# A change to a kernel

A Trainium2 kernel in raw Bass. Each change is traced through the code before it is run; then its result is given, and at the end why.

## The inputs

From the reference program:

~~~python
kernel_name = 'mk_gnn_preln_d4_gnn_r8_d6eeb2'
~~~

The reference program's inputs, by name, type and shape:

~~~text
x: float32 [1250, 512]
src: int32 [21250]
dst: int32 [21250]
edge_attr_128: float32 [21250, 128]
edge_weight: float32 [21250]
edge_weight1: float32 [21250, 1]
L0_gnn_W_self: float32 [512, 512]
L0_gnn_W_neigh: float32 [512, 512]
L0_gnn_bias: float32 [512]
L0_gnn_gamma: float32 [512]
L0_gnn_beta: float32 [512]
L1_gnn_W1: float32 [512, 256]
L1_gnn_b1: float32 [256]
L1_gnn_W2: float32 [256, 512]
L1_gnn_b2: float32 [512]
L2_gnn_W1: float32 [512, 640]
L2_gnn_b1: float32 [512]
L2_gnn_W2: float32 [512, 512]
L2_gnn_b2: float32 [512]
L2_gnn_W_ih: float32 [1536, 512]
L2_gnn_W_hh: float32 [1536, 512]
L2_gnn_b_ih: float32 [1536]
L2_gnn_b_hh: float32 [1536]
L2_gnn_gamma: float32 [512]
L2_gnn_beta: float32 [512]
L2_gnn_run_mean: float32 [512]
L2_gnn_run_var: float32 [512]
L3_gnn_W: float32 [512, 512]
L3_gnn_b: float32 [512]
~~~

## The kernel

This version passes the check below. Parts that the changes do not touch are left out, as marked.

~~~python
from contextlib import ExitStack
import numpy as np
import concourse.bass as bass
from concourse import mybir
F32 = mybir.dt.float32
I32 = mybir.dt.int32
F32R = mybir.dt.float32r
BF16 = mybir.dt.bfloat16
ALU = mybir.AluOpType
ACT = mybir.ActivationFunctionType
AX_X = mybir.AxisListType.X
P = 128
N = 1250
E = 21250
D = 512
DH = 256
DE = 128
NT = -(-N // P)
KT = D // P
# ... lines 20 to 24 left out
PAIR = 2 * P
CELLS = NT * NT
CELL_PAIRS = (E + CELLS * (PAIR - 1)) // PAIR
CELL_PAIRS = -(-CELL_PAIRS // 4) * 4
CELL_CHUNKS = 2 * CELL_PAIRS
DST_PAIRS = -(-((E + NT * (PAIR - 1)) // PAIR) // 4) * 4
DST_CHUNKS = 2 * DST_PAIRS
AW = CELLS * P
# ... lines 33 to 42 left out
def build_gnn(nc, x_in, src_in, dst_in, attr_in, w_in, w1_in, w_self, w_neigh, b0, gamma0, beta0,
              w1_1, b1_1, w2_1, b2_1, w1_2, b1_2, w2_2, b2_2, w_ih, w_hh, b_ih, b_hh,
# ... lines 45 to 50 left out
    wt_dram = {n: nc.dram_tensor("wt_" + n, (P, KT * D), F32, kind="Internal").ap() for n in wt_names}
    c_dram = [nc.dram_tensor(f"c{k}", (P, D), F32, kind="Internal").ap() for k in range(3)]
    h0_dram = nc.dram_tensor("h0", (P, NT * D), F32, kind="Internal").ap()
    ys_dram = nc.dram_tensor("ys", (P, NT * D), F32, kind="Internal").ap()
    adj3_dram = nc.dram_tensor("adj3", (P, AW), F32, kind="Internal").ap()
    w1e_dram = nc.dram_tensor("wt_w1e", (P, D), F32, kind="Internal").ap()
    with ExitStack() as ctx:
        def sb(name, shape, dt=F32):
            return ctx.enter_context(nc.sbuf_tensor(name, shape, dt))
        def sem(name):
            return ctx.enter_context(nc.semaphore(name))
# ... lines 62 to 68 left out
        h3 = parts3[:, 0:2 * NT * D].rearrange("p (a s f) -> p a s f", a=2, s=NT)
        a3 = parts3[:, 2 * NT * D:].rearrange("p (b a s d) -> p b a s d", b=2, a=2, s=NT)
        arena = sb("arena", [P, 2 * AW + 3 * NT * D])
        adj = arena[:, 0:2 * AW]
        matrices = arena[:, 0:3 * AW].rearrange("p (m f) -> p m f", m=3)
        nodes = arena[:, 2 * AW:].rearrange("p (a t d) -> p a t d", a=3, t=NT)
        xs = nodes[:, 0]
        h = nodes[:, 1]
        g = arena[:, 2 * AW + 2 * NT * D:]
        ws = sb("ws", [P, 2, KT, D])
# ... lines 79 to 88 left out
        ones = sb("ones", [P, 1])
# ... lines 90 to 94 left out
        deg = sb("deg", [P, 2 * NT])
# ... lines 96 to 99 left out
        places_at = sb("places_at", [1, CELL_PAIRS + DST_PAIRS], I32)
        cell_at = places_at[:, 0:CELL_PAIRS]
        dst_at = places_at[:, CELL_PAIRS:]
        gidx = sb("gidx", [P, GROUP], I32)
        cring = tiles[:, 3, 0:COL * 4].rearrange("p (c w) -> p c w", c=COL)
        pb = [ctx.enter_context(nc.psum_tensor(f"pb{n}", [P, 512], F32)) for n in range(8)]
        adj3 = adj.rearrange("p (m c d) -> p m c d", m=2, c=CELLS)
        wst = g[:, 0:2 * KT * 640].rearrange("p (b k f) -> p b k f", b=2, k=KT)
# ... lines 108 to 115 left out
        assert 2 * SW + B1 * THIRD <= 2 * AW and B2 * J <= B1 * THIRD
        xf = xs.rearrange("p t d -> p (t d)")
# ... lines 118 to 144 left out
        assert GROUP * P + GROUP // 2 * 3 * P <= arena.shape[1] - 3 * AW
        spare = arena[:, 3 * AW:]
# ... lines 147 to 149 left out
        deg_parts = spare[:, 0:2 * NT * P].rearrange("p (m t d) -> p m t d", m=2, t=NT)
        def ohd(k, n):
            return ohd_a[:, k:k + n] if k < 4 else ohd_b[:, k - 4:k - 4 + n]
        hf = h.rearrange("p t d -> p (t d)")
        w2_raw = hf[:, 0:KT * D].rearrange("p (k f) -> p k f", k=KT)
        m_out = hf[:, KT * D:2 * KT * D].rearrange("p (k f) -> p k f", k=KT)
        b2_wide = hf[:, 2 * KT * D:2 * KT * D + D].rearrange("p (k f) -> p k f", k=KT)
        c_out = hf[:, 2 * KT * D + D:2 * KT * D + 2 * D]
        b2_col = vec[:, 0, 0:KT]
        early = adj[:, 0:6 * D].rearrange("p (b f) -> p b f", b=6)
        he, ye = early[:, 0:4], early[:, 4:6]
        agg0 = g[:, 2048:2048 + 2 * D].rearrange("p (b f) -> p b f", b=2)
        aggT0 = g[:, 3072:3072 + 2 * D].rearrange("p (b k n) -> p b k n", b=2, k=KT)
        y0 = g[:, 4096:4096 + 2 * D].rearrange("p (b f) -> p b f", b=2)
        hT = tiles[:, 0:2].rearrange("p b (k n) -> p b k n", k=KT)
        g1 = g[:, 0:NT * DH].rearrange("p (t f) -> p t f", t=NT)
        x1 = g[:, NT * DH:2 * NT * DH].rearrange("p (t f) -> p t f", t=NT)
        a1 = tiles[:, 2, :].rearrange("p (b f) -> p b f", b=2)
        a1T = tiles[:, 3, :].rearrange("p (b k n) -> p b k n", b=2, k=2)
        y1 = tiles[:, 0:2]
        w1_sb = ws[:, 1].rearrange("p k f -> p (k f)")[:, 0:KT * DH].rearrange("p (k f) -> p k f", k=KT)
        w2_sb = ws[:, 1].rearrange("p k f -> p (k f)")[:, KT * DH:KT * DH + 2 * D].rearrange("p (k f) -> p k f", k=2)
        r2 = g.rearrange("p (t f) -> p t f", t=NT)
        gru_w = adj[:, 4 * (D + P):4 * (D + P) + 6 * KT * D].rearrange("p (b k f) -> p b k f", b=6, k=KT)
        acur = [4 * (D + P) + 6 * KT * D]
# ... lines 175 to 186 left out
        h2T = rows[:, 0:2].rearrange("p b (k n) -> p b k n", k=KT)
# ... lines 188 to 195 left out
        adj_part3 = adj[:, at3:at3 + 2 * NT * P].rearrange("p (b s d) -> p b s d", b=2, s=NT)
        b1_v, bx_v, by_v, bz_v, bw_v, cr_v, cz_v, cn_v = (vec2[:, k] for k in range(8))
        sc_v, sh_v = free[:, 0:D], free[:, D:2 * D]
# ... lines 199 to 216 left out
        for_act, act_read = sem("for_act"), sem("act_read")
        for_dve, dve_read = sem("for_dve"), sem("dve_read")
# ... lines 219 to 221 left out
        cells_loaded = sem("cells_loaded")
        e_loaded = [sem(f"e_loaded{k}") for k in range(2)]
        e_ready = sem("e_ready")
        e_scattered = [sem(f"e_scattered{k}") for k in range(COL)]
        x_free = sem("x_free")
# ... lines 227 to 233 stand in the diff
        b2_loaded, b2_ready = sem("b2_loaded"), sem("b2_ready")
        xe_loaded = [sem(f"xe_loaded{k}") for k in range(NT)]
        he_ready = sem("he_ready")
        he_stored = [sem(f"he_stored{k}") for k in range(4)]
        ye_stored = [sem(f"ye_stored{k}") for k in range(2)]
        h0_loaded = [sem(f"h0_loaded{k}") for k in range(2)]
        ys_loaded = [sem(f"ys_loaded{k}") for k in range(2)]
        y_used = sem("y_used")
        high3, low3 = sem("high3"), sem("low3")
        p_loaded, w3_loaded = sem("p_loaded"), sem("w3_loaded")
        h_ready = sem("h_ready")
        w_loaded = sem("w_loaded")
# ... lines 246 to 257 left out
        gate_in, gate_out = sem("gate_in"), sem("gate_out")
# ... lines 259 to 261 left out
                  ("neigh", 0), ("self", 0)]
        PREFIX2_AFTER = 8
        act_jobs = []
        for n, (name, third) in enumerate(blocks):
            act_jobs += [("w", n, k) for k in range(5 if n == 0 else KT)]
# ... lines 267 to 273 stand in the diff
        act_jobs += h1_jobs + [("a1T", t) for t in range(NT)]
        act_jobs += [("h2T", t) for t in range(NT)]
# ... lines 276 to 293 stand in the diff
        ROOT = numbered(root_jobs)
        A_LOW3 = [1] + [NT + 1 + t for t in range(1, NT)]
        wj = {b: A[("w", b, KT - 1 if b else 4)] + 1 for b in range(len(blocks))}
        raw_src = {"w1h": w1_2, "ih0": w_ih, "ih1": w_ih, "ih2": w_ih, "hh0": w_hh, "hh1": w_hh,
                   "hh2": w_hh, "w3": w_3, "self": w_self, "neigh": w_neigh}
        def act_bank(job):
            return pb[A[job] % 4]
        def dve_bank(job):
            return pb[4 + V[job] % 4]
# ... lines 303 to 305 left out
        def store_weights(sp, n):
            sp.wait_ge(act_read, wj[n])
            if n == 0:
                sp.dma_start(w1e_dram, tiles[:, 0]).then_inc(wt_stored[0], 16)
            sp.dma_start(wt_dram[blocks[n][0]], ws[:, n % 2].rearrange("p k f -> p (k f)")).then_inc(wt_stored[n % 2], 16)
        @block.sync
        def _(sp):
# ... lines 313 to 320 left out
            for k in range(KT):
# ... lines 322 to 326 left out
            part = zd // 6
            dz = dst_rows.rearrange("(p c) w -> p (c w)", p=P)
            for k in range(6):
                sp.dma_start(dz[:, k * part:(k + 1) * part], h.rearrange("p t d -> p (t d)")[:, 0:part]).then_inc(zeroed, 16)
            for n, (name, third) in enumerate(blocks):
                if n >= 2:
                    sp.wait_ge(for_act, wj[n - 2])
# ... lines 334 to 342 left out
                if blocks[n - 2][0][0:2] == "ih":
                    gate = blocks[n - 2][1]
                    sp.wait_ge(act_read, A[("c", gate)] + 1)
# ... lines 346 to 352 left out
            for t in range(NT):
                n = P if t + 1 < NT else LAST
                sp.dma_start(xs[0:n, t], x_in[t * P:t * P + n, :]).then_inc(xe_loaded[t], 16)
            for t in range(1, NT + 2):
                if t <= NT:
                    sp.wait_ge(he_ready, t)
                    sp.dma_start(h0_dram[:, (t - 1) * D:t * D], he[:, (t - 1) % 4]).then_inc(he_stored[(t - 1) % 4], 16)
                if t >= 2:
# ... lines 361 to 368 stand in the diff
                         cell_rows.rearrange("(p c) w -> p (c w)", p=P)[:, 0:CELL_CHUNKS * 4]).then_inc(cells_loaded, 16)
            edge_v = attr_in[0:JV * P, :].rearrange("(p j) f -> p j f", j=JV)
# ... lines 371 to 391 stand in the diff
                    sp.wait_ge(adj3_stored[0], 16)
                sp.dma_start(xs[:, t], x_in[t * P:(t + 1) * P, :]).then_inc(loaded, 16)
            sp.dma_start(xs[0:LAST, NT - 1], x_in[(NT - 1) * P:N, :]).then_inc(loaded, 16)
            turns = J // COL
            def edge_turn(i, last):
# ... lines 397 to 412 left out
            sp.wait_ge(for_dve, V[("y0", NT - 1)] + 1)
            sp.dma_start(ws[:, 0].rearrange("p k f -> p (k f)"), wt_dram["w1h"]).then_inc(p_loaded, 16)
            sp.wait_ge(h_ready, NT)
            sp.dma_start(vec[:, 0, 0:DH], b1_1.rearrange("(a f) -> a f", a=1).to_broadcast([P, DH])).then_inc(vec_loaded, 16)
            sp.dma_start(vec[:, 1], b2_1.rearrange("(a f) -> a f", a=1).to_broadcast([P, D])).then_inc(vec_loaded, 16)
            sp.wait_ge(for_dve, V[("a1", NT - 1)] + 1)
            sp.dma_start(b1_v, b1_2.rearrange("(a f) -> a f", a=1).to_broadcast([P, D])).then_inc(b1_loaded, 16)
            for v, row in ((bx_v, b_ih[0:D]), (by_v, b_ih[D:2 * D]), (bz_v, b_ih[2 * D:3 * D]),
                           (bw_v, b_hh[2 * D:3 * D]), (sc_v, gamma2), (sh_v, beta2)):
# ... lines 422 to 425 left out
            sp.wait_ge(h_ready, 2 * NT)
            sp.dma_start(vec[:, 0], b_hh[0:D].rearrange("(a f) -> a f", a=1).to_broadcast([P, D])).then_inc(vec2_loaded, 16)
            sp.dma_start(vec[:, 1], b_hh[D:2 * D].rearrange("(a f) -> a f", a=1).to_broadcast([P, D])).then_inc(vec2_loaded, 16)
            for t in range(NT):
                sp.wait_ge(dve_read, V[("p2", t)] + 1)
# ... lines 431 to 450 left out
            sp.dma_start(ws[:, 1].rearrange("p k f -> p (k f)"), wt_dram["w3"]).then_inc(w3_loaded, 16)
            sp.wait_ge(sums_added, DST_PAIRS)
            def load_adj3(t):
                sp.dma_start(adj_part3[:, t % 2], adj3_dram.rearrange("p (t s d) -> p t s d", t=NT, s=NT)[:, t]
                             ).then_inc(adj3_loaded[t % 2], 16)
            load_adj3(0)
            load_adj3(1)
            for t in range(2, NT):
                sp.wait_ge(low3, A_LOW3[t - 2])
                load_adj3(t)
            for t in range(NT):
                n = P if t + 1 < NT else LAST
                sp.wait_ge(x_done, t + 1)
                sp.dma_start(out[t * P:t * P + n, :], xs[0:n, t]).then_inc(stored, 16)
            sp.wait_ge(stored, 16 * NT)
        @block.gpsimd
        def _(pool):
# ... lines 468 to 488 left out
            nc.gpsimd.memset(ones[:], 1.0).then_inc(const_ready, 1)
            pool.wait_ge(zeroed, 16 * 7)
            pool.wait_ge(b2_loaded, 16 * KT)
            passed()
            nc.gpsimd.tensor_copy(b2_wide, b2_col.unsqueeze(2).to_broadcast([P, KT, P])).then_inc(b2_ready, 1)
            def cell_turn(i):
                for q in range(2):
                    c = slice(4 * q, 4 * q + 4)
# ... lines 497 to 506 left out
            for part in range(3):
                pool.wait_ge(order_ready[0], part + 1)
                first = part * (THIRD // COL)
                if part == 0:
                    cell_turn(0)
                    first = 1
                with pool.Fori(first, (part + 1) * (THIRD // COL)) as i:
                    cell_turn(i)
            pool.wait_ge(cells_loaded, 16)
            def weights_turn(i):
                for q in range(4):
# ... lines 518 to 520 left out
                    nc.gpsimd.tensor_tensor(hot[:, :, 1:3], hot[:, :, 0:1].to_broadcast([P, 2, 2, P]),
                                            cellm[:, bass.ds(GROUP * i + 2 * q, 2), 2:4].unsqueeze(3).to_broadcast([P, 2, 2, P]),
                                            ALU.mult).then_inc(weighted, 1)
# ... lines 524 to 529 left out
            def edge_turn(i, last):
                for q in range(2):
                    c = slice(4 * q, 4 * q + 4)
# ... lines 533 to 548 left out
            pool.wait_ge(h_ready, 2 * NT)
# ... lines 550 to 567 left out
        def _(act):
            def copy_job(job, dst, src=None):
                act.wait_ge(for_act, A[job] + 1)
                b = act_bank(job)
                nc.scalar.copy(dst, b[:, 0:src] if src else b[:]).then_inc(act_read, 1)
            for n in range(len(blocks)):
# ... lines 574 to 576 left out
                elif m >= 0:
                    act.wait_ge(for_act, A[("c", blocks[m][1])] + 1)
                for k in range(KT):
                    copy_job(("w", n, k), ws[:, n % 2, k])
                if n == 0:
                    copy_job(("w", 0, 4), tiles[:, 0])
                if blocks[n][0][0:2] == "ih":
# ... lines 584 to 586 left out
                    for k in range(KT):
                        copy_job(("m", gate, k), m_out[:, k])
                    copy_job(("c", gate), c_out)
            def flat(t4):
                return t4.rearrange("p k n -> p (k n)")
            def one_hot_sources():
                def turn(i):
                    for q in range(4):
                        at_least(act, block_done, 4 * i + q - 3)
                        for k in (2 * q, 2 * q + 1):
                            ins = nc.scalar.activation(ohs[:, k], iota1[:], ACT.Abs,
                                                       bias=cellm[:, bass.ds(GROUP * i + k, 1), 0:1].rearrange("p a w -> p (a w)"))
                        ins.then_inc(src_distance, 1)
# ... lines 600 to 605 left out
            def root(job, ap):
                act.wait_ge(square_ready, ROOT[job] + 1)
# ... lines 608 to 611 left out
            for t in range(NT):
                if t >= 2:
                    act.wait_ge(for_dve, V[("ys", t - 2)] + 1)
                copy_job(("hsT", t), flat(hT[:, t % 2]))
                if t + 2 < NT:
                    root(("he", t + 2), one_rstd[:])
# ... lines 618 to 638 stand in the diff
                    root(("y0", NT - 1), one_rstd[:])
                if n == 9:
                    root(("h1", NT - 1), rstd[:, NT - 1:NT])
                if kind == "g1":
                    act.wait_ge(for_act, A[("g1", t)] + 1)
                    nc.scalar.activation(g1[:, t], act_bank(("g1", t))[:, 0:DH], ACT.Copy,
                                         scale=dinv[:, t:t + 1]).then_inc(act_read, 1)
                else:
# ... lines 647 to 656 stand in the diff
            act.wait_ge(for_dve, V[("a1", NT - 1)] + 1)
            for t in range(NT):
                if t >= 2:
                    act.wait_ge(for_dve, V[("p2", t - 2)] + 1)
                copy_job(("h2T", t), flat(h2T[:, t % 2]))
# ... lines 662 to 665 left out
            def turned_copy(c, k):
                act.wait_ge(turned, c + 1)
                at_least(act, edge_mm, c - 3)
                nc.scalar.copy(erowT[:, k % 4], pb[k % 2][:, 0:P]).then_inc(turned_read, 1)
# ... lines 670 to 693 left out
                turn(i, False)
            turn(DST_CHUNKS // GROUP - 1, True)
            root("bn", vec[:, 1])
            def copies(t):
                if t >= 2:
# ... lines 699 to 704 stand in the diff
                    copies(t + 1)
# ... lines 706 to 731 stand in the diff
                at_least(pe, act_read, A[job] - 3)
                return act_bank(job)
            def to_dve(job):
                at_least(pe, dve_read, V[job] - 3)
                return dve_bank(job)
            def turn_tile(job, tile):
                b = to_act(job)
                k = tile.shape[-1] // P
                for q in range(k):
                    ins = nc.tensor.transpose(b[:, q * P:(q + 1) * P], tile[:, q * P:(q + 1) * P], ident[:])
                ins.then_inc(for_act, 1)
            def sort_products(job, cols):
                b = to_dve(job)
                nc.tensor.matmul(b[:, 0:cols], tri, ptot[:, 0:cols], start=True, stop=True)
                nc.tensor.matmul(b[:, 128:128 + cols], onesq, ptot[:, 0:cols], start=True, stop=True).then_inc(for_dve, 1)
            def linear(job, parts, wide):
                b, done = (to_dve(job), for_dve) if job in V else (to_act(job), for_act)
                n = sum(x.shape[1] for x, _ in parts)
                m = 0
                for x, w in parts:
                    for k in range(x.shape[1]):
                        ins = nc.tensor.matmul(b[:, 0:wide], x[:, k], w[:, k], start=m == 0, stop=m == n - 1)
                        m += 1
                ins.then_inc(done, 1)
            def turn_weights(n):
                pe.wait_ge(raw_loaded[n % 2], 16 * (n // 2 + 1))
                for k in range(5 if n == 0 else KT):
                    b = to_act(("w", n, k))
                    f = (k * P) % 640
                    for o in range(KT):
                        ins = nc.tensor.transpose(b[:, o * P:(o + 1) * P], wst[:, n % 2, o, f:f + P], ident[:])
                    ins.then_inc(for_act, 1)
            pe.wait_ge(const_ready, 10)
            pe.wait_ge(totals_ready, 1)
            sort_products("prefix1", B1)
            for n in range(len(blocks)):
                turn_weights(n)
                if n == PREFIX2_AFTER:
                    pe.wait_ge(totals_ready, 2)
                    sort_products("prefix2", B2)
                if blocks[n][0][0:2] == "ih":
# ... lines 773 to 775 left out
                    pe.wait_ge(act_read, wj[n])
                    for k in range(KT + 1):
                        job = ("m", gate, k) if k < KT else ("c", gate)
                        b = to_act(job)
                        for o in range(KT):
                            left = w2_raw[:, o, k * P:(k + 1) * P] if k < KT else b2_wide[:, o]
                            ins = nc.tensor.matmul(b[:], left, ws[:, n % 2, o], start=o == 0, stop=o == KT - 1)
                        ins.then_inc(for_act, 1)
            pe.wait_ge(sorted_all, 1)
            b = to_dve("tables")
            nc.tensor.matmul(b[0:1, 0:P], tabf[:, 0:1], ident[:], start=True, stop=True)
            nc.tensor.matmul(b[0:1, P:2 * P], tabf[:, 1:2], ident[:], start=True, stop=True)
            nc.tensor.matmul(b[0:1, 2 * P:3 * P], tabf[:, 2:3], ident[:], start=True, stop=True).then_inc(for_dve, 1)
            def build_blocks():
                def turn(i):
                    for q in range(4):
                        n = 4 * i + q
                        at_least(pe, block_added, n - 3)
                        pe.wait_ge(src_hot, n + 1)
                        pe.wait_ge(weighted, n + 1)
                        for k in range(2):
                            ins = nc.tensor.matmul(pb[q][:, 0:3 * P], ohs[:, 2 * q + k],
                                                   ohd(2 * q + k, 1).rearrange("p a m d -> p (a m d)"), start=k == 0, stop=k == 1)
                        ins.then_inc(block_done, 1)
                turn(0)
                with pe.Fori(1, CELL_PAIRS // 4) as i:
                    turn(i)
            pe.wait_ge(he_ready, 1)
            turn_tile(("hsT", 0), he[:, 0])
            for t in range(NT):
                if t + 1 < NT:
                    pe.wait_ge(he_ready, t + 2)
                    turn_tile(("hsT", t + 1), he[:, (t + 1) % 4])
# ... lines 809 to 836 stand in the diff
            for t in range(NT):
                pe.wait_ge(h_ready, t + 1)
                turn_tile(("h1T", t), h[:, t])
                if t:
                    pe.wait_ge(act_read, A[("h1T", t - 1)] + 1)
                    linear(("g1", t - 1), [(hT[:, (t - 1) % 2], w1_sb)], DH)
            pe.wait_ge(act_read, A[("h1T", NT - 1)] + 1)
            linear(("g1", NT - 1), [(hT[:, (NT - 1) % 2], w1_sb)], DH)
            pe.wait_ge(act_read, A[("g1", NT - 1)] + 1)
            for t in range(NT):
# ... lines 847 to 857 stand in the diff
            for t in range(NT):
                pe.wait_ge(h_ready, NT + t + 1)
                turn_tile(("h2T", t), h[:, t])
                if t:
                    pe.wait_ge(act_read, A[("h2T", t - 1)] + 1)
                    linear(("p2", t - 1), [(h2T[:, (t - 1) % 2], ws[:, 0])], D)
            pe.wait_ge(act_read, A[("h2T", NT - 1)] + 1)
            linear(("p2", NT - 1), [(h2T[:, (NT - 1) % 2], ws[:, 0])], D)
            pe.wait_ge(w1e_loaded, 16)
            pe.wait_ge(dve_read, V[("p2", NT - 1)] + 1)
# ... lines 868 to 906 left out
            def blocks4(tile):
                return tile.rearrange("p (k n) -> p k n", k=KT)
# ... lines 909 to 912 left out
            for t in range(NT):
                if t + 1 < NT:
                    turns2(t + 1)
                pe.wait_ge(act_read, A[("hgT", t)] + 1)
# ... lines 917 to 922 left out
            def sum_neighbours3(t):
                b = to_dve(("agg3", t))
                pe.wait_ge(low3, A_LOW3[t])
                for k in range(NT):
                    if t == 0:
                        pe.wait_ge(low3, k + 2)
                    for left, right in ((0, 0), (0, 1), (1, 0)):
# ... lines 930 to 941 stand in the diff
        def _(dve):
            chain = [0]
            def link(ins):
                chain[0] += 1
                ins.then_inc(step, 1)
                dve.wait_ge(step, chain[0])
# ... lines 948 to 956 left out
            link(vstt(cell_f, dt_f, float(NT), st_f, ALU.mult, ALU.add))
# ... lines 958 to 960 left out
            link(vts(pay1[:, :, 0], st_f, 1.0, -1.0, ALU.add, ALU.mult))
# ... lines 962 to 967 left out
            link(vts(pay2[:, :, 1], dt_f, 1.0, -1.0, ALU.add, ALU.mult))
            def places(buckets, bucket_of, chunks, job, idx, tab_cols, width, ready):
# ... lines 970 to 977 left out
                vtt(ptot[:, 1:buckets], pcum[:, 1:buckets], pcum[:, 0:buckets - 1],
                    ALU.subtract).then_inc(totals_ready, 1)
                b = dve_bank(job)
                dve.wait_ge(for_dve, V[job] + 1)
# ... lines 982 to 987 left out
                link(vtt(offs[:, 0:buckets], endp[:, 0:buckets], nsup[:, 0:buckets], ALU.subtract))
                link(vts(offs[:, 0:buckets], offs[:, 0:buckets], float(PAIR), None, ALU.mult))
                link(nc.vector.memset(offs[:, buckets - 1:buckets], float(chunks * P)))
                link(vtt(offs[:, 0:buckets], offs[:, 0:buckets], b[:, 0:buckets], ALU.add))
                link(vtt(offs[:, 0:buckets], offs[:, 0:buckets], pcum[:, 0:buckets], ALU.subtract))
                link(vtt(offs[:, 0:buckets], offs[:, 0:buckets], ptot[:, 0:buckets], ALU.add))
                ins = vts(offs[:, 0:buckets], offs[:, 0:buckets], -1.0, None, ALU.add)
                ins.then_inc(dve_read, 1)
                dve.wait_ge(dve_read, V[job] + 1)
                for lo in range(0, J, width):
                    c = slice(lo, lo + width)
                    part = sel[:, 0:buckets * width].rearrange("p (b j) -> p b j", b=buckets)
                    for q in range(buckets):
                        ins = vstt(part[:, q], csb[:, q, c], offs[:, q:q + 1], ohb[:, q, c], ALU.add, ALU.mult)
                    link(ins)
                    link(nc.vector.tensor_reduce(sum_a[:, c], part.rearrange("p b j -> p j b"), AX_X, ALU.add))
# ... lines 1004 to 1008 left out
                    link(vstt(sum_a[:, c], sum_a[:, c], float(chunks + SPARE), sum_b[:, c], ALU.mult, ALU.add))
# ... lines 1010 to 1013 left out
            places(B1, cell_b, CELL_CHUNKS, "prefix1", idx1, [0, 1], THIRD, order_ready[0])
            link(vts(tabf[:, 0:2], tabf[:, 0:2], float(CELLS - 1), float(P), ALU.min, ALU.mult))
            places(B2, dt_b, DST_CHUNKS, "prefix2", idx2, [2], J, order_ready[1])
            vts(tabf[:, 2:3], tabf[:, 2:3], float(NT - 1), float(D), ALU.min, ALU.mult).then_inc(sorted_all, 1)
            nc.vector.memset(xs[:, NT - 1], 0.0).then_inc(x_free, 1)
            nc.vector.memset(adj[:, 6 * D:], 0.0)
            b = dve_bank("tables")
            dve.wait_ge(for_dve, V["tables"] + 1)
            link(nc.vector.tensor_copy(cell_at, b[0:1, 0:CELL_PAIRS]))
            nc.vector.tensor_copy(dst_at, b[0:1, 2 * P:2 * P + DST_PAIRS]).then_inc(dve_read, 1)
            dve.wait_ge(dve_read, V["tables"] + 1)
            def inverse_root(job, ap, square):
                square.then_inc(square_ready, 1)
                dve.wait_ge(root_ready, ROOT[job] + 1)
                link(nc.vector.reciprocal(ap, ap))
            def layernorm(job, dst, src):
                link(nc.vector.bn_stats(stats[:], src))
                link(nc.vector.bn_aggr(one_mv[:], stats[:]))
                inverse_root(job, one_rstd[:], vts(one_rstd[:], one_mv[:, 1:2], LN_EPS, None, ALU.add))
                link(vts(dst, src, one_mv[:, 0:1], one_rstd[:], ALU.subtract, ALU.mult))
            def relu_norm(job, first, end):
                inverse_root(job, rstd[:, first:end], vts(rstd[:, first:end], mv[:, first:end, 1], LN_EPS, None, ALU.add))
                for t in range(first, end):
                    link(vts(h[:, t], xs[:, t], mv[:, t, 0:1], rstd[:, t:t + 1], ALU.subtract, ALU.mult))
                    vts(h[:, t], h[:, t], 0.0, None, ALU.max).then_inc(h_ready, 1)
            def read(job, emit):
                dve.wait_ge(for_dve, V[job] + 1)
                emit(dve_bank(job)).then_inc(dve_read, 1)
                dve.wait_ge(dve_read, V[job] + 1)
            dve.wait_ge(vec_loaded, 48)
            def norm0(t):
                if t >= 4:
                    dve.wait_ge(he_stored[t % 4], 16 * (t // 4))
                    dve.wait_ge(for_act, A[("hsT", t - 4)] + 1)
                dve.wait_ge(xe_loaded[t], 16)
                layernorm(("he", t), he[:, t % 4], xs[:, t])
# ... lines 1050 to 1052 left out
            for t in range(NT):
# ... lines 1054 to 1057 left out
                read(("ys", t), lambda b: vtt(ye[:, t % 2], b[:], vec[:, 0], ALU.add))
            dve.wait_ge(for_act, A[("hsT", NT - 1)] + 1)
            dve.wait_ge(m_stored, 16 * 6)
            for k in range(4):
                dve.wait_ge(he_stored[k], 16 * ((NT + 3 - k) // 4))
# ... lines 1063 to 1065 left out
            link(nc.vector.memset(arena[:, 2 * AW:3 * AW], 0.0))
# ... lines 1067 to 1071 left out
            def add_block(i, q):
# ... lines 1073 to 1075 left out
                at_least(dve, block_added, n)
                cell = matrices[:, :, bass.ds(at, P)]
                vtt(cell, pb[q][:, 0:3 * P].rearrange("p (m d) -> p m d", m=3), cell, ALU.add).then_inc(block_added, 1)
# ... lines 1079 to 1085 left out
            turns = CELL_PAIRS // 4
# ... lines 1087 to 1091 left out
            turn(turns - 1, True)
            dve.wait_ge(block_added, CELL_PAIRS)
            for m in range(2):
                for t in range(NT):
                    ins = nc.vector.tensor_reduce(deg_parts[:, m, t], adj3[:, m, t * NT:(t + 1) * NT].rearrange("p s d -> p d s"),
                                                  AX_X, ALU.add)
# ... lines 1098 to 1120 stand in the diff
                read(("y0", t), lambda b: vtt(y, b[:], y, ALU.add))
                layernorm(("y0", t), y, y)
                link(vtt(y, y, vec[:, 1], ALU.mult))
                link(vtt(y, y, vec[:, 2], ALU.add))
                if t == 0:
                    dve.wait_ge(loaded, 16 * NT)
                chain[0] += 1
                vtt(xs[:, t], xs[:, t], y, ALU.add).then_inc(step, 1)
                dve.wait_ge(step, chain[0])
                dve.sem_inc(y_used, 1)
                link(nc.vector.bn_stats(stats[:], xs[:, t]))
# ... lines 1132 to 1134 left out
            for t in range(NT):
                x = x1[:, t]
                read(("x1", t), lambda b: vtt(x, b[:, 0:DH], g1[:, t], ALU.add))
                link(vstt(x, x, dinv[:, t:t + 1], vec[:, 0, 0:DH], ALU.mult, ALU.add))
                vts(x, x, 0.0, dinv[:, t:t + 1], ALU.max, ALU.mult).then_inc(x1_ready, 1)
            dve.wait_ge(x1_ready, NT)
            def sum1(t):
                if t >= 2:
# ... lines 1143 to 1151 stand in the diff
                inverse_root(("n1", t), one_rstd[:], vts(one_rstd[:], one_rstd[:], 1e-24, None, ALU.max))
                link(vstt(xs[:, t], y, one_rstd[:], xs[:, t], ALU.mult, ALU.add))
                layernorm(("h2", t), h[:, t], xs[:, t])
                vts(h[:, t], h[:, t], 0.0, None, ALU.max).then_inc(h_ready, 1)
            dve.wait_ge(b1_loaded, 16)
            for t in range(NT):
                if t >= 2:
                    dve.wait_ge(p_stored[t % 2], 16 * (t // 2))
                read(("p2", t), lambda b: vtt(tiles[:, 2 + t % 2], b[:], b1_v, ALU.add))
# ... lines 1161 to 1168 left out
            def low(i, k):
                dve.wait_ge(high_ready, GROUP * i + k + 1)
                vstt(low_part[:, k % 4], rows[:, k], 0.0, high[:, k % 4].bitcast(F32), ALU.max, ALU.subtract).then_inc(msg_ready, 1)
# ... lines 1172 to 1193 left out
            turn(turns - 1, False, True)
            add_sums(turns - 1, 3)
            dve.wait_ge(vec2_loaded, 16 * 13)
            inverse_root("bn", vec[:, 1], vts(vec[:, 1], vec[:, 1], BN_EPS, None, ALU.add))
            link(vtt(sc_v, sc_v, vec[:, 1], ALU.mult))
# ... lines 1199 to 1204 stand in the diff
                for gate, name, c_v, b_v in ((r, "r", cr_v, bx_v), (z, "z", cz_v, by_v)):
                    read((name, t), lambda b: vstt(gate, c_v, count, b[:], ALU.mult, ALU.add))
                    vtt(gate, gate, b_v, ALU.add).then_inc(gate_in, 1)
# ... lines 1208 to 1224 stand in the diff
            def sum3(t):
# ... lines 1226 to 1245 stand in the diff
        "L0_gnn_bias", "L0_gnn_gamma", "L0_gnn_beta", "L1_gnn_W1", "L1_gnn_b1", "L1_gnn_W2", "L1_gnn_b2",
        "L2_gnn_W1", "L2_gnn_b1", "L2_gnn_W2", "L2_gnn_b2", "L2_gnn_W_ih", "L2_gnn_W_hh", "L2_gnn_b_ih",
        "L2_gnn_b_hh", "L2_gnn_gamma", "L2_gnn_beta", "L2_gnn_run_mean", "L2_gnn_run_var", "L3_gnn_W", "L3_gnn_b"]
def kernel(**inputs):
    import numpy as _np
    import concourse.bacc as _bacc
# ... lines 1252 to 1263 left out
~~~

## The check

Each version is built for the chip and then run in the instruction-level simulator with its race detector on. The run must end, and the outputs must be finite and agree with the reference within bounds. A version can fail by a data race, a semaphore race, a deadlock, NaN or inf, wrong values, a read of memory that it has not written, or a refusal by the build. The simulator fills memory that was never written with NaN and refuses most reads of bytes that still belong to an earlier tile. The race detector takes semaphore waits and drains, with what follows from them, as order. Queue order serves between TensorE's matmuls and transposes, except in the row-tile case below; on another engine it does not order a compute instruction's write after an earlier compute instruction's read, whatever the distance. It also counts as data races, when nothing orders them, two engines on one PSUM bank and 32-partition quadrant, reads included; two matmuls from different row tiles of one tiling mode into one bank and quadrant; and two Pool instructions in which different Q7 cores both read or both write the same 16 partitions, the cores being counted from each operand's start partition. A wait on an engine's compute instruction covers its earlier compute instructions. Most reads of SBUF or PSUM bytes last written under another tensor's name are refused, padding included.

## Change 1, to the kernel above

~~~diff
--- before.py
+++ after.py
@@ -227,7 +227,7 @@
         src_distance, src_hot = sem("src_distance"), sem("src_hot")
         dst_hot, weighted = sem("dst_hot"), sem("weighted")
         block_done, block_added = sem("block_done"), sem("block_added")
-        adj3_stored = [sem(f"adj3_stored{k}") for k in range(3)]
+        adj3_stored = [sem(f"adj3_stored{k}") for k in range(4)]
         adj3_loaded = [sem(f"adj3_loaded{k}") for k in range(2)]
         deg_ready = sem("deg_ready")
         w2_loaded, m_stored = sem("w2_loaded"), sem("m_stored")
@@ -267,7 +267,7 @@
             if name[0:2] == "ih":
                 act_jobs += [("m", third, k) for k in range(KT)] + [("c", third)]
         act_jobs += [("hsT", t) for t in range(NT)]
-        act_jobs += [("agg0T", t) for t in range(NT)]
+        act_jobs += ["deg"] + [("agg0T", t) for t in range(NT)]
         h1_jobs = [("h1T", 0)]
         for t in range(NT):
             h1_jobs += ([("h1T", t + 1)] if t + 1 < NT else []) + [("g1", t)]
@@ -276,18 +276,18 @@
         act_jobs += [(kind, t) for t in range(NT) for kind in ("r2T", "hgT")]
         act_jobs += [("agg3T", t) for t in range(NT)]
         A = numbered(act_jobs)
-        dve_jobs = ["prefix1", "prefix2", "tables"] + [("ys", t) for t in range(NT)] + ["deg", ("agg0", 0)]
-        for t in range(NT):
-            dve_jobs += ([("agg0", t + 1)] if t + 1 < NT else []) + [("y0", t)]
-        dve_jobs += [("x1", t) for t in range(NT)] + [("a1", 0)]
-        for t in range(NT):
-            dve_jobs += ([("a1", t + 1)] if t + 1 < NT else []) + [("y1", t)]
+        dve_jobs = ["prefix1", "prefix2", "tables"] + [("ys", t) for t in range(NT)]
+        def sums_then(a, y):
+            order = [(a, 0), (a, 1)]
+            for t in range(NT):
+                order += ([(a, t + 2)] if t + 2 < NT else []) + [(y, t)]
+            return order
+        dve_jobs += sums_then("agg0", "y0")
+        dve_jobs += [("x1", t) for t in range(NT)] + sums_then("a1", "y1")
         dve_jobs += [("p2", t) for t in range(NT)]
         for t in range(NT):
             dve_jobs += [("r", t), ("z", t), ("hn", t), ("in", t)]
-        dve_jobs += [("agg3", 0)]
-        for t in range(NT):
-            dve_jobs += ([("agg3", t + 1)] if t + 1 < NT else []) + [("y3", t)]
+        dve_jobs += sums_then("agg3", "y3")
         V = numbered(dve_jobs)
         root_jobs = [("he", t) for t in range(NT)] + ["dinv"] + [("y0", t) for t in range(NT - 1)] + ["h1", ("y0", NT - 1), ("h1", NT - 1)]
         root_jobs += [(kind, t) for t in range(NT) for kind in ("n1", "h2")] + ["bn"] + [("h3", t) for t in range(NT)]
@@ -361,8 +361,9 @@
                     sp.wait_ge(dve_read, V[("ys", t - 2)] + 1)
                     sp.dma_start(ys_dram[:, (t - 2) * D:(t - 1) * D], ye[:, t % 2]).then_inc(ye_stored[t % 2], 16)
             sp.wait_ge(for_dve, V[("ys", NT - 1)] + 1)
-            sp.dma_start(w1_sb, w1_1.rearrange("(k p) f -> p k f", p=P)).then_inc(w_loaded, 16)
-            sp.dma_start(w2_sb, w2_1.rearrange("(k p) f -> p k f", p=P)).then_inc(w_loaded, 16)
+            for k in range(4):
+                sp.wait_ge(he_stored[k], 16 * ((NT + 3 - k) // 4))
+            sp.dma_start(ws[:, 1].rearrange("p k f -> p (k f)"), h0_dram[:, 0:KT * D]).then_inc(h0_loaded[0], 16)
             for k in range(COL):
                 sp.wait_ge(c_scattered[k], 16 * (J // COL))
             sp.dma_start(cellm[:].rearrange("p c w -> p (c w)"),
@@ -371,21 +372,18 @@
             for q in range(2):
                 sp.dma_start(ering[:, 4 * q:4 * q + 4, 0:DE], edge_v[:, 4 * q:4 * q + 4, :]).then_inc(e_loaded[q], 16)
             sp.wait_ge(block_added, CELL_PAIRS)
-            edges3 = [0, NT * D, 2 * NT * D, AW]
+            edges3 = [0, NT * D, (NT + KT) * D, 2 * NT * D, AW]
             def store3(k):
                 part3 = slice(edges3[k], edges3[k + 1])
                 sp.dma_start(adj3_dram[:, part3], matrices[:, 2, part3]).then_inc(adj3_stored[k], 16)
+            store3(2)
+            sp.wait_ge(adj3_stored[2], 16)
+            sp.dma_start(hf[:, KT * D:], h0_dram[:, KT * D:]).then_inc(h0_loaded[1], 16)
+            store3(3)
             store3(1)
-            for k in range(4):
-                sp.wait_ge(he_stored[k], 16 * ((NT + 3 - k) // 4))
+            store3(0)
             for k in range(2):
                 sp.wait_ge(ye_stored[k], 16 * (NT // 2))
-            sp.wait_ge(adj3_stored[1], 16)
-            for k in range(2):
-                part = slice(k * NT * D // 2, (k + 1) * NT * D // 2)
-                sp.dma_start(hf[:, part], h0_dram[:, part]).then_inc(h0_loaded[k], 16)
-            store3(2)
-            store3(0)
             sp.wait_ge(x_free, 2)
             for t in range(NT - 1):
                 if t == 0:
@@ -618,21 +616,28 @@
             act.wait_ge(cells_loaded, 16)
             act.wait_ge(for_act, wj[len(blocks) - 1])
             one_hot_sources()
+            copy_job("deg", deg[:], 2 * NT)
             root("dinv", dinv[:])
             def load_ys(t):
                 nc.scalar.dma_start(y0[:, t % 2], ys_dram[:, t * D:(t + 1) * D]).then_inc(ys_loaded[t % 2], 16)
-            act.wait_ge(dve_read, V["deg"] + 1)
             load_ys(0)
             load_ys(1)
-            for t in range(NT):
+            def turned0(t):
                 if t >= 2:
                     act.wait_ge(for_dve, V[("y0", t - 2)] + 1)
                 copy_job(("agg0T", t), flat(aggT0[:, t % 2]))
+            turned0(0)
+            for t in range(NT):
+                if t + 1 < NT:
+                    turned0(t + 1)
                 if t < NT - 1:
                     root(("y0", t), one_rstd[:])
                 if 1 <= t < NT - 1:
                     act.wait_ge(y_used, t)
                     load_ys(t + 1)
+            act.wait_ge(for_dve, V[("agg0", NT - 1)] + 1)
+            nc.scalar.dma_start(w1_sb, w1_1.rearrange("(k p) f -> p k f", p=P)).then_inc(w_loaded, 16)
+            nc.scalar.dma_start(w2_sb, w2_1.rearrange("(k p) f -> p k f", p=P)).then_inc(w_loaded, 16)
             root("h1", rstd[:, 0:NT - 1])
             for n, (kind, t) in enumerate(h1_jobs):
                 if n == 5:
@@ -647,10 +652,14 @@
                     if t >= 2:
                         act.wait_ge(for_act, A[("g1", t - 2)] + 1)
                     copy_job(("h1T", t), flat(hT[:, t % 2]))
-            for t in range(NT):
+            def turned1(t):
                 if t >= 2:
                     act.wait_ge(for_dve, V[("y1", t - 2)] + 1)
                 copy_job(("a1T", t), flat(a1T[:, t % 2]), DH)
+            turned1(0)
+            for t in range(NT):
+                if t + 1 < NT:
+                    turned1(t + 1)
                 if t < NT - 1:
                     root(("n1", t), one_rstd[:])
                     root(("h2", t), one_rstd[:])
@@ -699,6 +708,14 @@
                     act.wait_ge(for_dve, V[("in", t - 2)] + 1)
                 copy_job(("r2T", t), r2T[t % 2])
                 copy_job(("hgT", t), hgT[t % 2])
+            def high_matrix(t):
+                act.wait_ge(adj3_loaded[t % 2], 16 * (t // 2 + 1))
+                if t >= 2:
+                    act.wait_ge(for_dve, V[("agg3", t - 2)] + 1)
+                nc.scalar.copy(a3[:, t % 2, 0], adj_part3[:, t % 2]).then_inc(high3, 1)
+            def high_rows(k):
+                act.wait_ge(h_ready, 2 * NT + k + 1)
+                nc.scalar.copy(h3[:, 0, k], h[:, k]).then_inc(high3, 1)
             copies(0)
             for t in range(NT):
                 if t + 1 < NT:
@@ -706,26 +723,28 @@
                 for k in range(2):
                     act.wait_ge(gate_in, 3 * t + k + 1)
                     nc.scalar.activation(gates[:, k], gates[:, k], ACT.Sigmoid).then_inc(gate_out, 1)
+                if t == NT - 1:
+                    act.wait_ge(for_dve, V[("in", t)] + 1)
+                    high_matrix(0)
                 act.wait_ge(gate_in, 3 * t + 3)
                 nc.scalar.activation(gates[:, 2], gates[:, 2], ACT.Tanh).then_inc(gate_out, 1)
+                if t == NT - 1:
+                    for k in range(KT):
+                        high_rows(k)
                 root(("h3", t), one_rstd[:])
-            def high_matrix(t):
-                act.wait_ge(adj3_loaded[t % 2], 16 * (t // 2 + 1))
-                if t >= 2:
-                    act.wait_ge(for_dve, V[("agg3", t - 2)] + 1)
-                nc.scalar.copy(a3[:, t % 2, 0], adj_part3[:, t % 2]).then_inc(high3, 1)
-            act.wait_ge(for_dve, V[("in", NT - 1)] + 1)
-            act.wait_ge(h_ready, 3 * NT)
-            high_matrix(0)
-            for k in range(NT):
-                nc.scalar.copy(h3[:, 0, k], h[:, k]).then_inc(high3, 1)
+            for k in range(KT, NT):
+                high_rows(k)
             high_matrix(1)
-            for t in range(NT):
-                if t + 2 < NT:
-                    high_matrix(t + 2)
+            high_matrix(2)
+            def turned3(t):
                 if t >= 2:
                     act.wait_ge(for_dve, V[("y3", t - 2)] + 1)
                 copy_job(("agg3T", t), flat(hT[:, t % 2]))
+            turned3(0)
+            for t in range(NT - 1):
+                if t + 3 < NT:
+                    high_matrix(t + 3)
+                turned3(t + 1)
         @block.tensor
         def _(pe):
             def to_act(job):
@@ -809,28 +828,44 @@
                 pe.wait_ge(act_read, A[("hsT", t)] + 1)
                 linear(("ys", t), [(hT[:, t % 2], ws[:, 1])], D)
             build_blocks()
-            pe.wait_ge(deg_ready, 1)
-            b = to_dve("deg")
-            for m in range(2):
-                for t in range(NT):
-                    ins = nc.tensor.matmul(b[:, m * NT + t:m * NT + t + 1], deg_parts[:, m, t], ones[:], start=True, stop=True)
-            ins.then_inc(for_dve, 1)
             def matrix(m, t):
                 return adj3[:, m, t * NT:(t + 1) * NT]
             def sum_neighbours(job, blocks_of, rows_of, wide):
                 b = to_dve(job)
                 for s in range(NT):
-                    if job == ("agg0", 0) and s % (NT // 2) == 0:
-                        pe.wait_ge(h0_loaded[s // (NT // 2)], 16)
                     ins = nc.tensor.matmul(b[:, 0:wide], blocks_of[:, s], rows_of[:, s, 0:wide],
                                            start=s == 0, stop=s == NT - 1)
                 ins.then_inc(for_dve, 1)
-            sum_neighbours(("agg0", 0), matrix(0, 0), h, D)
-            for t in range(NT):
-                if t + 1 < NT:
-                    sum_neighbours(("agg0", t + 1), matrix(0, t + 1), h, D)
+            def sum0(t, tiles_of):
+                b = to_dve(("agg0", t))
+                for s in tiles_of:
+                    ins = nc.tensor.matmul(b[:], matrix(0, t)[:, s], ws[:, 1, s] if s < KT else h[:, s],
+                                           start=s == 0, stop=s == NT - 1)
+                if tiles_of[-1] == NT - 1:
+                    ins.then_inc(for_dve, 1)
+            pe.wait_ge(block_added, CELL_PAIRS)
+            pe.wait_ge(h0_loaded[0], 16)
+            for t in range(3):
+                sum0(t, range(KT))
+            pe.wait_ge(h0_loaded[1], 16)
+            sum0(0, range(KT, NT))
+            sum0(1, range(KT, NT))
+            pe.wait_ge(deg_ready, 1)
+            b = to_act("deg")
+            for m in range(2):
+                for t in range(NT):
+                    ins = nc.tensor.matmul(b[:, m * NT + t:m * NT + t + 1], deg_parts[:, m, t], ones[:], start=True, stop=True)
+            ins.then_inc(for_act, 1)
+            def turn0(t):
                 pe.wait_ge(dve_read, V[("agg0", t)] + 1)
                 turn_tile(("agg0T", t), agg0[:, t % 2])
+            for t in range(NT):
+                if t + 2 < NT:
+                    sum0(t + 2, range(KT, NT) if t == 0 else range(NT))
+                if t == 0:
+                    turn0(0)
+                if t + 1 < NT:
+                    turn0(t + 1)
                 pe.wait_ge(act_read, A[("agg0T", t)] + 1)
                 linear(("y0", t), [(aggT0[:, t % 2], ws[:, 0])], D)
             pe.wait_ge(w_loaded, 32)
@@ -847,11 +882,16 @@
                 sum_neighbours(("x1", t), matrix(1, t), g1, DH)
             pe.wait_ge(x1_ready, NT)
             sum_neighbours(("a1", 0), matrix(1, 0), x1, DH)
-            for t in range(NT):
-                if t + 1 < NT:
-                    sum_neighbours(("a1", t + 1), matrix(1, t + 1), x1, DH)
+            sum_neighbours(("a1", 1), matrix(1, 1), x1, DH)
+            def turn1(t):
                 pe.wait_ge(dve_read, V[("a1", t)] + 1)
                 turn_tile(("a1T", t), a1[:, t % 2])
+            turn1(0)
+            for t in range(NT):
+                if t + 2 < NT:
+                    sum_neighbours(("a1", t + 2), matrix(1, t + 2), x1, DH)
+                if t + 1 < NT:
+                    turn1(t + 1)
                 pe.wait_ge(act_read, A[("a1T", t)] + 1)
                 linear(("y1", t), [(a1T[:, t % 2], w2_sb)], D)
             pe.wait_ge(p_loaded, 16)
@@ -930,12 +970,17 @@
                         ins = nc.tensor.matmul(b[:], a3[:, t % 2, left, k], h3[:, right, k], start=k == 0 and left + right == 0,
                                                stop=k == NT - 1 and left == 1)
                 ins.then_inc(for_dve, 1)
-            sum_neighbours3(0)
-            for t in range(NT):
-                if t + 1 < NT:
-                    sum_neighbours3(t + 1)
+            def turn3(t):
                 pe.wait_ge(dve_read, V[("agg3", t)] + 1)
                 turn_tile(("agg3T", t), tiles[:, 2 + t % 2])
+            sum_neighbours3(0)
+            sum_neighbours3(1)
+            turn3(0)
+            for t in range(NT):
+                if t + 2 < NT:
+                    sum_neighbours3(t + 2)
+                if t + 1 < NT:
+                    turn3(t + 1)
                 pe.wait_ge(act_read, A[("agg3T", t)] + 1)
                 linear(("y3", t), [(hT[:, t % 2], ws[:, 1])], D)
         @block.vector
@@ -1098,23 +1143,25 @@
             ins.then_inc(deg_ready, 1)
             dve.wait_ge(adj3_stored[0], 16)
             nc.vector.memset(xs[:, NT - 1], 0.0).then_inc(x_free, 1)
-            read("deg", lambda b: nc.vector.tensor_copy(deg[:], b[:, 0:2 * NT]))
+            dve.wait_ge(act_read, A["deg"] + 1)
             link(vts(invc[:], deg[:, 0:NT], 1.0, None, ALU.max))
             link(nc.vector.reciprocal(invc[:], invc[:]))
             link(vts(dmask[:], deg[:, NT:2 * NT], 1.0, None, ALU.add))
             inverse_root("dinv", dinv[:], vts(dinv[:], dmask[:], 2.0 ** -116, None, ALU.max))
             link(vts(dmask[:], dmask[:], 0.0, None, ALU.is_gt))
             link(vtt(dinv[:], dinv[:], dmask[:], ALU.mult))
-            dve.wait_ge(adj3_stored[2], 16)
+            dve.wait_ge(adj3_stored[3], 16)
             def mean0(t):
                 if t >= 2:
                     dve.wait_ge(for_act, A[("agg0T", t - 2)] + 1)
                 read(("agg0", t), lambda b: vts(agg0[:, t % 2], b[:], invc[:, t:t + 1], None, ALU.mult))
             mean0(0)
-            for t in range(NT):
-                if t + 1 < NT:
-                    mean0(t + 1)
-                else:
+            mean0(1)
+            for t in range(NT):
+                if t + 2 < NT:
+                    mean0(t + 2)
+                if t == NT - 1:
+                    dve.wait_ge(adj3_stored[1], 16)
                     relu_norm("h1", 0, NT - 1)
                 y = y0[:, t % 2]
                 dve.wait_ge(ys_loaded[t % 2], 16 * (t // 2 + 1))
@@ -1143,9 +1190,10 @@
                     dve.wait_ge(for_act, A[("a1T", t - 2)] + 1)
                 read(("a1", t), lambda b: vtt(a1[:, t % 2], b[:, 0:DH], x1[:, t], ALU.add))
             sum1(0)
-            for t in range(NT):
-                if t + 1 < NT:
-                    sum1(t + 1)
+            sum1(1)
+            for t in range(NT):
+                if t + 2 < NT:
+                    sum1(t + 2)
                 y = y1[:, t % 2]
                 read(("y1", t), lambda b: vstt(y, b[:], dinv[:, t:t + 1], vec[:, 1], ALU.mult, ALU.add))
                 link(nc.vector.tensor_tensor_reduce(h[:, t], y, y, 1.0, 0.0, ALU.mult, ALU.add, one_rstd[:]))
@@ -1199,6 +1247,12 @@
             link(vtt(vec[:, 0], vec[:, 0], sc_v, ALU.mult))
             link(vtt(sh_v, sh_v, vec[:, 0], ALU.subtract))
             dve.wait_ge(sums_added, DST_PAIRS)
+            def low_matrix(t):
+                dve.wait_ge(high3, A_LOW3[t])
+                vtt(a3[:, t % 2, 1], adj_part3[:, t % 2], a3[:, t % 2, 0].bitcast(F32), ALU.subtract).then_inc(low3, 1)
+            def low_rows(k):
+                dve.wait_ge(high3, k + 2)
+                vtt(h3[:, 1, k], h[:, k], h3[:, 0, k].bitcast(F32), ALU.subtract).then_inc(low3, 1)
             for t in range(NT):
                 r, z, n, m = (gates[:, k] for k in range(4))
                 count = deg[:, t:t + 1]
@@ -1208,17 +1262,25 @@
                 read(("hn", t), lambda b: vtt(n, b[:], bw_v, ALU.add))
                 dve.wait_ge(gate_out, 3 * t + 1)
                 link(vtt(n, n, r, ALU.mult))
+                dve.wait_ge(gate_out, 3 * t + 2)
+                link(vtt(z, z, sc_v, ALU.mult))
+                factor, rest = r, xs[:, t]
+                link(vtt(factor, sc_v, z, ALU.subtract))
+                link(vtt(z, z, h[:, t], ALU.mult))
+                link(vtt(z, z, h[:, t], ALU.add))
+                link(vtt(z, z, sh_v, ALU.add))
+                link(vtt(rest, rest, z, ALU.add))
                 read(("in", t), lambda b: vstt(m, cn_v, count, b[:], ALU.mult, ALU.add))
                 link(vtt(m, m, bz_v, ALU.add))
                 vtt(n, n, m, ALU.add).then_inc(gate_in, 1)
-                link(vtt(xs[:, t], xs[:, t], h[:, t], ALU.add))
+                if t == NT - 1:
+                    low_matrix(0)
                 dve.wait_ge(gate_out, 3 * t + 3)
-                link(vtt(m, h[:, t], n, ALU.subtract))
-                link(vtt(m, m, z, ALU.mult))
-                link(vtt(m, m, n, ALU.add))
-                link(vtt(m, m, sc_v, ALU.mult))
-                link(vtt(m, m, sh_v, ALU.add))
-                link(vtt(xs[:, t], xs[:, t], m, ALU.add))
+                link(vtt(n, n, factor, ALU.mult))
+                link(vtt(xs[:, t], xs[:, t], n, ALU.add))
+                if t == NT - 1:
+                    for k in range(KT):
+                        low_rows(k)
                 layernorm(("h3", t), h[:, t], xs[:, t])
                 vts(h[:, t], h[:, t], 0.0, None, ALU.max).then_inc(h_ready, 1)
             dve.wait_ge(vec_loaded, 96)
@@ -1226,20 +1288,17 @@
                 if t >= 2:
                     dve.wait_ge(for_act, A[("agg3T", t - 2)] + 1)
                 read(("agg3", t), lambda b: nc.vector.tensor_copy(tiles[:, 2 + t % 2], b[:]))
-            def low_matrix(t):
-                dve.wait_ge(high3, A_LOW3[t])
-                vtt(a3[:, t % 2, 1], adj_part3[:, t % 2], a3[:, t % 2, 0].bitcast(F32), ALU.subtract).then_inc(low3, 1)
-            low_matrix(0)
-            for k in range(NT):
-                dve.wait_ge(high3, k + 2)
-                vtt(h3[:, 1, k], h[:, k], h3[:, 0, k].bitcast(F32), ALU.subtract).then_inc(low3, 1)
+            for k in range(KT, NT):
+                low_rows(k)
             low_matrix(1)
             sum3(0)
-            for t in range(NT):
+            low_matrix(2)
+            sum3(1)
+            for t in range(NT):
+                if t + 3 < NT:
+                    low_matrix(t + 3)
                 if t + 2 < NT:
-                    low_matrix(t + 2)
-                if t + 1 < NT:
-                    sum3(t + 1)
+                    sum3(t + 2)
                 read(("y3", t), lambda b: vtt(xs[:, t], b[:], xs[:, t], ALU.add))
                 vtt(xs[:, t], xs[:, t], vec[:, 2], ALU.add).then_inc(x_done, 1)
 _INS = ["x", "src", "dst", "edge_attr_128", "edge_weight", "edge_weight1", "L0_gnn_W_self", "L0_gnn_W_neigh",
~~~

### Trace

1. Hunks in order.
- Semaphores: `adj3_stored` goes from three to four.
- Jobs: "deg" moves from V (banks pb[4..7]) to A (banks pb[0..3]). `sums_then` gives a0, a1, a2, y0, a3, y1, and so on.
- SP: `h0_dram[:, 0:KT*D]` goes to `ws[:, 1]` and the rest to `hf[:, KT*D:]`. The third matrix is stored in four parts, in the order 2, 3, 1, 0. The `ye_stored` waits now stand after all of the stores.
- ACT: it copies deg, runs one transpose ahead, loads w1 and w2, and starts layer 3 splitting inside GRU tile 9.
- PE: partial sums for agg0 tiles 0..2 stay open. Sums run two ahead and turns one ahead.
- DVE: means and sums run two ahead, the gate algebra is reordered, and low parts are interleaved.

2. Geometry. NT=10, KT=4, AW=12800. Matrix 2 is arena 25600..38400. It covers xs (25600..30720), h (30720..35840) and g[0:2560]. `edges3` = [0, 5120, 7168, 10240, 12800]. Part 0 is xs, part 1 is h[0:2048], part 2 is h[2048:5120], and part 3 is g[0:2560]. SP waits `adj3_stored[2]` before the load into h[2048:], so that overwrite is ordered.

3. Do other overwrites of matrix 2 still wait? agg0 starts at g[2048], and DVE waits `adj3_stored[3]`. relu_norm writes h[0:2048], and DVE waits `adj3_stored[1]` first. xs is written after `adj3_stored[0]`. The later `load_adj3` follows h_ready waits on SP, so parts 1 and 3 precede it through DVE.

4. Is `ws[:, 1]` free? SP waits for_dve for ys 9, its last matmul use. The he_stored waits (48, 48, 32, 32) match the ten stores, so h0_dram has landed. PE waits `h0_loaded[0]`, then reads `ws[:, 1, s]` for s<4. The slot is reloaded by ACT only after for_dve for agg0 9.

5. Does ACT read ys_dram before it is stored? In the old code, SP's ye_stored waits preceded store3(0), and that fed DVE and then ACT. Now store3(0) is issued before them, so that path is gone. ACT still reaches `load_ys(0)` only after `root("dinv")`, which waits for DVE. DVE zeroed adj before the block sums. `ye` is adj[4D:6D], and the printed memset clears only from 6D. The clearing of 0:6D and any ye_stored wait are in left-out lines 1063-1065. Zeroing `ye` needs those stores finished, so an order must exist there in the passing code; the line itself is unseen.

6. Open groups. Let a0=V 13, a1=14, a2=15, y0=16, a3=17. PE begins three groups with start=True in three different banks, and nothing else writes those banks before their stop. The Trainium skill says a first matmul clears bits over its own bank, so the partial sums survive. for_dve rises as a0, a1, a2, y0, matching V. a3 needs a0 read (17-4=13), and y0 tile 1 (18) needs a1 read. For t from 2 to 7, a(t+2) needs a(t) and y(t) needs y(t-2). All of these reads happen earlier in DVE's order. The last sum, a9, is at t=7, followed by y7, y8, y9 in both lists.

7. deg. PE waits deg_ready, uses an ACT bank, and DVE finished reading pb[0..3] at block_added CELL_PAIRS. ACT copies 20 columns, and DVE waits act_read A["deg"]+1. deg_parts is g[2560:5120], overlapping agg0, aggT0 and y0. DVE's mean0 follows the deg copy, and ACT's load_ys and turned0 follow its own for_act wait. The matmul reads are therefore over.

8. agg0 ring. At t=0 DVE mean0(2) waits agg0T 0, and PE issues turn0(0) after sum0(2), which does not need mean0(2). At t=1 turn0(2) needs mean0(2), which is done. ACT's turned0(2) waits y0 tile 0, done. root y0 t follows turned0(t+1), which PE issues before linear y0 t. At t=9 DVE asks for root h1, and ACT is past its loop with agg0 9 long summed. No cycle is formed.

9. a1/y1 follows the same pattern. a1 slot t%2 is rewritten after a1T t-2, and a1T slot after y1 t-2. The t=0, t=5 and t=9 trips close without a cycle. Root order n1, h2 is unchanged.

10. Gate algebra. The old value is xs + h + sc(n + z(h-n)) + sh. The new one is xs + (sc·z·h + h + sh) + n(sc - sc·z), which is equal. r is overwritten as `factor` after n·r, which is linked. z is read only after gate_out 3t+2, and tanh after 3t+3. Values hold.

11. Counts for layer 3. high3: matrix 0 gives 1, rows 0..9 give 2..11, matrix 1 gives 12, matrix 2 gives 13. A_LOW3 is [1, 12, 13, ...], so it matches. low3 goes 1, 2..11, 12, 13. ACT's high_matrix(0) comes before the last tanh, and DVE's low_matrix(0) comes after gate_in 30, so neither blocks the other. high_rows(k) waits h_ready 21+k, which is tile k's third normalisation.

12. Could high_matrix(2) lock? It waits agg3 0, and PE needs low3 up to 11, which DVE gives with no more from ACT than rows. It also needs adj3_loaded[0] at 32, and SP needs low3 1. high_matrix(3) waits agg3 1, which PE issues before turn3(0). At t=0 PE's sum 2 needs low3 13, which DVE raises before sum3(1). A middle trip: high 6 waits agg3 4, summed at PE t=2. The last is high 9 at ACT t=6, needing agg3 7 from PE t=5. turned3 runs 0..9 once each. a3 slot reuse is ordered by for_dve of agg3 t-2, and that sum already waited the low part.

13. What shares bytes with parts3? ACT now writes a3[:,0,0] and h3[:,0,0:4] while DVE still uses gates, bz_v and xs for tile 9. Formerly h_ready 3*NT stood before them. The definitions of parts3, gates and free are left out. PE's reads of gru_w and the turned tiles are covered by for_dve "in" 9. sc_v and sh_v were read before "in" 9, so they are covered if DVE's linked steps precede it. They do not necessarily precede PE's increment, so only placement closes sc_v, sh_v, bz_v and gates. The printed lines show no overlap.

14. Weighing. Every printed count, bank and wait agrees, and the matrix split is consistently guarded. The riskiest new access is ACT's early write into `a3` and `h3` during tile 9. `act.wait_ge(for_dve, V[("in", t)] + 1)` closes it against PE; against DVE it rests on unseen placement. No fault is shown, so a pass is forecast, with a data race as the remaining danger.

Verdict before the run: it passes the check (chance of passing: 74 in 100).

### Result

The version passed the check.

## Why change 1 passed

A near version deadlocked:

~~~text
DeadlockException: Deadlock detected!
simulate(): machine quiescent with 15 timeline(s) still parked — deadlock:
  Core 0: DVE waits for ACT, ACT waits for DVE.
  The program has branches, so an instruction said to be still to come may never run.
  Core 0: DVE is stuck at I-5556 (TensorScalarPtr, kernel.py:1147): act_read (Sem121) is 66 and must be >= 67. ACT I-1396 (TensorCopy, kernel.py:570) would add 1,
~~~

From that version to this one:

~~~diff
--- before.py
+++ after.py
@@ -617,8 +617,8 @@
             act.wait_ge(for_act, wj[len(blocks) - 1])
             one_hot_sources()
+            copy_job("deg", deg[:], 2 * NT)
             root("dinv", dinv[:])
             def load_ys(t):
                 nc.scalar.dma_start(y0[:, t % 2], ys_dram[:, t * D:(t + 1) * D]).then_inc(ys_loaded[t % 2], 16)
-            copy_job("deg", deg[:], 2 * NT)
             load_ys(0)
             load_ys(1)
~~~

The easiest place to break is the handover of `deg`, which this change moves from a DVE read to an ACT copy. DVE now waits with `dve.wait_ge(act_read, A["deg"] + 1)`, and only after that wait does it form `invc`, `dmask` and the square that `inverse_root("dinv", ...)` announces through `square_ready`. ACT's `root("dinv", dinv[:])` begins with `act.wait_ge(square_ready, ROOT[job] + 1)`. `copy_job("deg", deg[:], 2 * NT)` therefore has to stand before that root, and here it does.

The near version put the copy after the root. Its message fits: 41 weight copies for the ten blocks (names from `raw_src`), 15 for the three gates' m and c, and 10 `hsT` copies make 66, so `A["deg"]` is 66 and DVE waits for 67. DVE is stuck at a TensorScalarPtr, likely the `invc` one, and the message names ACT's TensorCopy as the missing increment. ACT, parked at the root, never reaches it.

The rule comes from the code and the message: an engine does not pass its own blocked wait. In the kernel before the change DVE read the deg bank itself, so ACT owed it nothing there.

On a chip. No chip run of this version is shown, and a pass in the simulator leaves that open.

The trace in hindsight. The forecast was right. Step 7 touched the deciding place ("ACT copies 20 columns, and DVE waits act_read") but compared the copy only with PE and the memory, never with `root("dinv", ...)`. Steps 8, 9 and 12 closed the ring orders.
Step 3 is false in "relu_norm writes h[0:2048]": `relu_norm("h1", 0, NT - 1)` writes tiles 0 to 8, h[0:4608]. The part above 2048 is covered by SP's wait on `adj3_stored[2]` before the load, then PE's sums, which DVE has read by then.
Step 5 guessed an order for `ye` from left-out lines, and step 13 rested on the unseen placement of `parts3` and the gates. The pass settles both doubts for the simulator only.

To carry over. When a result that one engine read for itself is handed over by a second engine's copy, check that the copy stands before every wait of the second engine that the first can meet only after receiving it.
